# A change to a kernel

A Trainium2 kernel in raw Bass. Each change is traced through the code before it is run; then its result is given, and at the end why.

## The inputs

From the reference program:

~~~python
kernel_name = 'mk_flamingo_gated_d1_seqx_r4_15d10f'
~~~

The reference program's inputs, by name, type and shape:

~~~text
x: float32 [8, 100, 1024]
ctx_4096: float32 [8, 361, 1024]
g_xattn: float32 [1]
g_ffn: float32 [1]
L0_xattn_Wq: float32 [1024, 4096]
L0_xattn_Wk: float32 [1024, 1024]
L0_xattn_Wv: float32 [1024, 1024]
L0_xattn_Wo: float32 [4096, 1024]
L0_xattn_q_norm_w: float32 [128]
L0_xattn_k_norm_w: float32 [128]
L0_ffn_router_w: float32 [8, 1024]
L0_ffn_router_b: float32 [8]
L0_ffn_A: float32 [8, 16, 1024]
L0_ffn_Bm: float32 [8, 1024, 16]
~~~

## The kernel

This version passes the check below. Parts that the changes do not touch are left out, as marked.

~~~python
from contextlib import ExitStack
import numpy as np
import concourse.bass as bass
from concourse import mybir
F32 = mybir.dt.float32
F32R = mybir.dt.float32r
U32 = mybir.dt.uint32
ACT = mybir.ActivationFunctionType
ALU = mybir.AluOpType
AX = mybir.AxisListType
P = 128
B = 8
NQ = 100
NC = 361
NK = NC + NQ
NKE = NK + NK % 2
D = 1024
C = D // P
HD = 128
H = 32
G = 8
R = H // G
# ... lines 23 to 29 stand in the diff
TH = 2
TB = B // TH
TW = TB * NQ
E = 8
ER = 128
AE = ER + E
# ... lines 36 to 38 left out
def build(nc, x, ctxT, Wq, Wkv, Wo, AR, BmT, vecs, rows, out):
    with ExitStack() as ctx:
        def sem(name):
            return ctx.enter_context(nc.semaphore(name))
        def sb(stack, name, shape, dt=F32):
            return stack.enter_context(nc.sbuf_tensor(name, shape, dt))
        xnT_d = nc.dram_tensor("xnT_d", [B, P, C, NQ], F32).ap()
        q_d = nc.dram_tensor("q_d", [G, P, B, QW], F32).ap()
        at_d = nc.dram_tensor("at_d", [STAGES, GH, P, QW], F32).ap()
        ident = sb(ctx, "ident", [P, P])
# ... lines 49 to 66 left out
        mx = sb(ctx, "mx", [P, R])
        nm = sb(ctx, "nm", [P, R])
        rqs = sb(ctx, "rqs", [P, R])
        nrq = sb(ctx, "nrq", [P, R])
        rs = sb(ctx, "rs", [P, R])
        rr = sb(ctx, "rr", [P, R])
        with ExitStack() as a1:
            xa = sb(a1, "xa", [P, B, D])
            xT_raw = sb(a1, "xT_raw", [P, B, C, NQ])
# ... lines 76 to 84 stand in the diff
            wq_raw = sb(a2, "wq_raw", [P, 2, C, HD])
            wq_hi = sb(a2, "wq_hi", [P, 2, C, HD], F32R)
            wq_lo = sb(a2, "wq_lo", [P, 2, C, HD], F32R)
            qo = sb(a2, "qo", [P, B, R, NQ])
            sq = sb(a2, "sq", [P, TH, TW])
        with ExitStack() as b2:
            k_raw = sb(b2, "k_raw", [P, 2, KT, KW])
            v_raw = sb(b2, "v_raw", [P, 2, KT, KW])
            ksq = sb(b2, "ksq", [P, KW])
            w_raw = sb(b2, "w_raw", [P, 2, 2 * KW])
            q_raw = sb(b2, "q_raw", [P, QW])
            q_hi = sb(b2, "q_hi", [P, QW], F32R)
            q_lo = sb(b2, "q_lo", [P, QW], F32R)
            k_n = sb(b2, "k_n", [P, KT, HD])
# ... lines 99 to 102 left out
            pr = sb(b2, "pr", [P, 2, R, NK])
# ... lines 104 to 129 left out
        bst.close()
        c1 = ctx.enter_context(ExitStack())
        wo_raw = sb(c1, "wo_raw", [P, 2, R, 512])
        at_raw = sb(c1, "at_raw", [P, 2, TB, QW])
        wo_hi = sb(c1, "wo_hi", [P, 2, R, 512], F32R)
        wo_lo = sb(c1, "wo_lo", [P, 2, R, 512], F32R)
        at_hi = sb(c1, "at_hi", [P, 2, TB, QW], F32R)
# ... lines 137 to 142 stand in the diff
        tanh_done = sem("tanh_done")
        cffn_done = sem("cffn_done")
        x_in = [sem(f"x_in{b}") for b in range(B)]
# ... lines 146 to 151 left out
        xt_raw_done = sem("xt_raw_done")
        xt_hi_done = sem("xt_hi_done")
        xt_lo_done = sem("xt_lo_done")
        xnT_stored = sem("xnT_stored")
# ... lines 156 to 164 left out
        rqt_done = sem("rqt_done")
        rq_done = sem("rq_done")
        pad_done = sem("pad_done")
# ... lines 168 to 174 stand in the diff
        v_proj_done = sem("v_proj_done")
        k_raw_done = sem("k_raw_done")
        ksq_done = sem("ksq_done")
        v_raw_done = sem("v_raw_done")
# ... lines 179 to 193 left out
        mx_done = sem("mx_done")
        nm_done = sem("nm_done")
        exp_done = sem("exp_done")
# ... lines 197 to 203 left out
        ao_stored = [sem("ao_stored0"), sem("ao_stored1")]
# ... lines 205 to 237 left out
        def later(n, k):
            return not isinstance(n, int) or n >= k
        def stages(eng, stage):
            stage(0, 0, 0)
            with eng.Fori(1, 6, 2) as s:
                stage(s, 1, 0)
                stage(s + 1, 0, 0)
            stage(7, 1, 0)
            with eng.Fori(8, 13, 2) as s:
                stage(s, 0, 1)
                stage(s + 1, 1, 1)
            stage(14, 0, 1)
            stage(15, 1, 1)
        def projects(s):
            return not isinstance(s, int) or s + 1 < STAGES
# ... lines 253 to 260 stand in the diff
            sp.dma_start(rowc[:], rows).then_inc(consts_in, 16)
            for b in range(B):
                sp.dma_start(xa[0:NQ, b, :], x[b]).then_inc(x_in[b], 16)
                if b < 2:
                    sp.dma_start(wq_raw[:, b], Wq[b]).then_inc(wq_in[b], 16)
            for b in range(B):
                sp.wait_ge(xt_raw_done, b + 1)
                sp.dma_start(xnT_d[b], xT_raw[:, b]).then_inc(xnT_stored, 16)
            def queries(g):
                for i in range(R):
                    h = 4 * g + i
                    if isinstance(h, int) and h < H - 2 or not isinstance(h, int):
                        sp.wait_ge(wq_lo_done, h + 1)
                        sp.dma_start(wq_raw[:, i % 2], Wq[h + 2] if isinstance(h, int) else
                                     Wq[bass.ds(h + 2, 1)].rearrange("o p c n -> p (o c) n")).then_inc(wq_in[i % 2], 16)
                    if isinstance(g, int) and g == 0:
                        for c in (2 * i, 2 * i + 1):
                            if c >= 2:
                                sp.wait_ge(w_lo_done, c - 1)
                            sp.dma_start(wstage(c), Wkv[0, :, c]).then_inc(w_in[c % 2], 16)
                sp.wait_ge(qo_done, 8 * g + 8)
                if isinstance(g, int):
                    sp.dma_start(q_d[g], qo[:].rearrange("p b i q -> p b (i q)")).then_inc(qo_stored, 16)
                else:
# ... lines 285 to 308 stand in the diff
                    sp.wait_ge(q_lo_done, u)
                else:
                    sp.wait_ge(qo_stored, 16 * G)
                if isinstance(s, int):
                    src = q_d[half * GH + j, :, s % B]
                else:
                    src = q_d[half * GH + j, :, bass.ds(s - B * half, 1)].rearrange("p o q -> p (o q)")
                sp.dma_start(q_raw[:], src).then_inc(q_in, 16)
            def store_attn(s, j):
                u = 4 * s + j
                sp.wait_ge(ao_done, u + 1)
# ... lines 320 to 344 stand in the diff
                if later(m, 2):
                    sp.wait_ge(wo_lo_done, 2 * m - 2)
                if isinstance(gp, int):
                    g = 2 * gp + k
                    wsrc = Wo[nh, g]
                    asrc = at_g[g // GH, TB * th:TB * th + TB, g % GH].rearrange("b p q -> p b q")
                else:
                    wsrc = Wo[nh, bass.ds(2 * gp + k, 1)].rearrange("o p i n -> p (o i) n")
                    asrc = at_g[bass.ds(gp // 2, 1), TB * th:TB * th + TB, bass.ds(gp % 2 * 2 + k, 1)]\
                        .rearrange("h b o p q -> p (h b o) q")
                sp.dma_start(wo_raw[:, k], wsrc).then_inc(wo_in[k], 16)
                sp.dma_start(at_raw[:, k], asrc).then_inc(wo_in[k], 16)
            def combo(th, nh, first=0):
                if not first:
                    chunk(th, nh, 0, 0)
                    chunk(th, nh, 0, 1)
# ... lines 361 to 371 stand in the diff
                sp.dma_start(xr[0:NQ, t % 2], x[t]).then_inc(xr_in[t % 2], 16)
            def store(t):
                sp.wait_ge(x2_done, 2 * t + 2)
                sp.dma_start(out[t], x2[0:NQ, t % 2]).then_inc(x2_stored[t % 2], 16)
            sp.wait_ge(ao_stored[0], 16 * 2 * STAGES)
            sp.wait_ge(ao_stored[1], 16 * 2 * STAGES)
# ... lines 378 to 397 left out
        def _(pool):
            pool.memset(ident[:], 0.0).then_inc(pool_consts, 1)
# ... lines 400 to 439 left out
        def _(pe):
            def three(o, lh, ll, rh, rl, start, stop):
                pe.matmul(o, lh, rh, start=start, stop=False)
                pe.matmul(o, lh, rl, start=False, stop=False)
                return pe.matmul(o, ll, rh, start=False, stop=stop)
            pe.wait_ge(pool_consts, 5)
            for b in range(B):
                pe.wait_ge(xn_done, b + 1)
                if b >= 2:
                    pe.wait_ge(xt_raw_done, b - 1)
                for c in range(C):
                    bank = ps[4 + 2 * (b % 2) + c // 4]
                    mm = pe.transpose(bank[:, (c % 4) * NQ:(c % 4 + 1) * NQ], xa[0:NQ, b, c * P:(c + 1) * P],
                                      ident[0:NQ, 0:NQ])
                mm.then_inc(xt_done, 1)
            def squares(h, th, i):
# ... lines 456 to 458 left out
                for b in range(TB):
                    mm = pe.matmul(ps[4 + i % 2][0:NQ, TB * th + b:TB * th + b + 1],
                                   sq[:, th, b * NQ:(b + 1) * NQ], ones[:], start=True, stop=True)
                mm.then_inc(ss_done, 1)
            def queries(g):
                for i in range(R):
                    h = 4 * g + i
                    pe.wait_ge(wq_lo_done, h + 1)
                    for th in range(TH):
                        if isinstance(g, int) and g == 0 and i == 0:
                            pe.wait_ge(xt_lo_done, TB * (th + 1))
# ... lines 470 to 472 left out
                        for c in range(C):
                            mm = three(o, wq_hi[:, i % 2, c], wq_lo[:, i % 2, c],
                                       xT_hi[:, c, th * TW:(th + 1) * TW], xT_lo[:, c, th * TW:(th + 1) * TW],
                                       c == 0, c == C - 1)
                        mm.then_inc(q_done, 1)
# ... lines 478 to 485 left out
            def proj_chunk(s, j, half, n):
                v = 4 * s + 4 + j
                isv, cc = n // 4, 2 * (n % 4)
                if n == 0:
                    pe.wait_ge(kv_lo_done, v + 1)
                    if later(v, 1):
                        pe.wait_ge(ksq_done, v)
                if n == 4 and later(v, 1):
                    pe.wait_ge(v_raw_done, v)
# ... lines 495 to 501 stand in the diff
                    mm.then_inc(k_proj_done, 1)
                if n == 7:
                    mm.then_inc(v_proj_done, 1)
            def turn_keys(u):
                pe.wait_ge(kn_done, u + 1)
                if later(u, 1):
# ... lines 508 to 523 stand in the diff
                    pe.wait_ge(p_done, 4 * u + 4)
                a = 4 * u + t
                if later(a, 2):
# ... lines 527 to 533 stand in the diff
                if t == 0:
                    pe.wait_ge(v_lo_done, u + 1)
                    if later(u, 1):
                        pe.wait_ge(ao_done, u)
                r = ROWS[t]
                mm = three(ps[BPV][:, 0:QW], v_hi[0:r, t], v_lo[0:r, t], pT_hi[0:r, t], pT_lo[0:r, t],
                           t == 0, t == KT - 1)
                if t == KT - 1:
                    mm.then_inc(pv_done, 1)
            def slot(s, j, half, attend, project):
                u = 4 * s + j
                prev = attend and later(u, 1)
                par = (j + 1) % 2
                nhalf = 1 if isinstance(s, int) and s == B - 1 else half
# ... lines 548 to 571 stand in the diff
                c_(4)
                if attend:
                    scores(u, 2)
                if prev:
                    values(u - 1, 2)
                c_(5)
                if attend:
                    scores(u, 3)
# ... lines 580 to 588 left out
            last = 4 * STAGES - 1
# ... lines 590 to 594 left out
            def chunk(th, nh, gp, k, first=False, last=False):
                m = 16 * th + 8 * nh + 2 * gp + k
                pe.wait_ge(wo_lo_done, 2 * m + 2)
                for i in range(R):
                    for n in range(4):
                        mm = three(ps[n][:, 0:TW].rearrange("p (b q) -> p b q", b=TB),
                                   wo_hi[:, k, i, n * P:(n + 1) * P], wo_lo[:, k, i, n * P:(n + 1) * P],
                                   at_hi[:, k, :, i * NQ:(i + 1) * NQ], at_lo[:, k, :, i * NQ:(i + 1) * NQ],
                                   first and i == 0, last and i == R - 1)
                return mm
            def combo(th, nh):
# ... lines 606 to 609 left out
                for k in range(2):
                    chunk(th, nh, 0, k, first=k == 0).then_inc(wo_used, 1)
                with pe.Fori(1, G // 2 - 1) as gp:
                    for k in range(2):
                        chunk(th, nh, gp, k).then_inc(wo_used, 1)
                for k in range(2):
                    chunk(th, nh, G // 2 - 1, k, last=k == 1).then_inc(wo_used, 1)
            def turn_out(t):
# ... lines 618 to 623 left out
                for c in range(C):
                    mm = pe.transpose(ps[4 + c // 4][0:NQ, (c % 4) * P:(c % 4 + 1) * P],
                                      oT[:, c, (t % TB) * NQ:(t % TB + 1) * NQ], ident[:])
                mm.then_inc(t1_done, 1)
            def turn_y(t):
# ... lines 629 to 631 left out
                for c in range(C):
                    mm = pe.transpose(ps[6 + c // 4][:, (c % 4) * NQ:(c % 4 + 1) * NQ],
                                      y[0:NQ, t % 2, c * P:(c + 1) * P], ident[0:NQ, 0:NQ])
                mm.then_inc(t2_done, 1)
            def low_rank(t):
# ... lines 637 to 641 left out
                for c in range(C):
                    mm = pe.matmul(ps[0][0:NQ, 0:AE], yT[:, t % 2, c], ar[:, c], start=(c == 0), stop=(c == C - 1))
                mm.then_inc(ae_done, 1)
            def turn_h(t):
# ... lines 646 to 648 left out
                pe.transpose(ps[1][:, 0:NQ], hw[0:NQ], ident[0:NQ, 0:NQ]).then_inc(t3_done, 1)
# ... lines 650 to 669 left out
            pe.wait_ge(x2_done, 2 * TB)
# ... lines 671 to 674 left out
        def _(act):
            act.wait_ge(consts_in, 32)
            act.activation(gates_t[:], rowc[:, 0:2], ACT.Tanh).then_inc(tanh_done, 1)
            def wq_split(g, i):
# ... lines 679 to 682 left out
                act.activation(wq_hi[:, k], wq_raw[:, k], ACT.Copy).then_inc(wq_hi_done, 1)
            wq_split(0, 0)
            wq_split(0, 1)
            for b in range(B):
                act.wait_ge(xt_done, b + 1)
                for n in range(2):
# ... lines 689 to 694 stand in the diff
                    if c == 0:
                        act.wait_ge(xt_lo_done, B)
                        act.wait_ge(xnT_stored, 16 * B)
                elif c == 0:
                    act.wait_ge(v_proj_done, 4 * B)
                act.activation(w_hi[:, c], wstage(c) if half == 0 else w_raw[:, c % 2], ACT.Copy).then_inc(w_hi_done, 1)
            def queries(g):
                for i in range(R):
# ... lines 703 to 710 left out
                    if isinstance(g, int) and g == 0:
                        w_split(2 * i, 0)
                        w_split(2 * i + 1, 0)
            queries(0)
            with act.Fori(1, G - 1) as g:
                queries(g)
# ... lines 717 to 727 stand in the diff
            def q_split(u):
                act.wait_ge(q_in, 16 * (u + 1))
                if later(u, 1):
                    act.wait_ge(s_done, 4 * u)
                act.activation(q_hi[:], q_raw[:], ACT.Copy).then_inc(q_hi_done, 1)
            def slot(s, j, par, half, attend, project):
                u, v = 4 * s + j, 4 * s + 4 + j
                prev = attend and later(u, 1)
                def p_split(t):
                    act.wait_ge(pt_done, 4 * (u - 1) + t + 1)
                    act.activation(pT_hi[0:ROWS[t], t], ps[BPT[t % 2]][0:ROWS[t], 0:QW], ACT.Copy).then_inc(pT_hi_done, 1)
                def exps(i):
                    a = 4 * u + i
# ... lines 741 to 747 stand in the diff
                    act.activation(kT_hi[:], ps[BKT][:, 0:NKE], ACT.Copy).then_inc(kT_hi_done, 1)
# ... lines 749 to 765 stand in the diff
                        act.wait_ge(kn_done, 4 * s)
                    act.activation(k_raw[:, 1 - par, j], ps[BK][:, 0:KW], ACT.Copy).then_inc(k_raw_done, 1)
# ... lines 768 to 782 stand in the diff
                    act.wait_ge(v_raw_done, 4 * s + 4)
                    if prev:
                        act.wait_ge(pv_done, u)
                    act.activation(v_hi[:], v_raw[:, par, :, j * HD:(j + 1) * HD], ACT.Copy).then_inc(v_hi_done, 1)
                    if j + 1 < GH or projects(s):
                        q_split(u + 1)
                if project:
                    act.wait_ge(v_proj_done, v + 1)
                    if j == 0 and later(s, 1):
                        act.wait_ge(v_lo_done, 4 * s)
                    act.activation(v_raw[:, 1 - par, j], ps[BV][:, 0:KW], ACT.Copy).then_inc(v_raw_done, 1)
# ... lines 794 to 797 left out
            last = 4 * STAGES - 1
            for t in range(KT):
                act.wait_ge(pt_done, 4 * last + t + 1)
                act.activation(pT_hi[0:ROWS[t], t], ps[BPT[t % 2]][0:ROWS[t], 0:QW], ACT.Copy).then_inc(pT_hi_done, 1)
            act.wait_ge(pv_done, last + 1)
            act.wait_ge(ao_stored[1], 16 * (2 * STAGES - 1))
            act.activation(ao[:, 1], ps[BPV][:, 0:QW], ACT.Copy).then_inc(ao_done, 1)
            def chunk(th, nh, gp, k):
                m = 16 * th + 8 * nh + 2 * gp + k
                act.wait_ge(wo_in[k], 32 * (8 * th + 4 * nh + gp + 1))
                if later(m, 2):
                    act.wait_ge(wo_used, m - 1)
                act.activation(wo_hi[:, k], wo_raw[:, k], ACT.Copy).then_inc(wo_hi_done, 1)
                act.activation(at_hi[:, k], at_raw[:, k], ACT.Copy).then_inc(wo_hi_done, 1)
# ... lines 812 to 817 left out
            def accumulators(th, nh):
                act.wait_ge(wo_used, 16 * th + 8 * nh + 8)
                for n in (2, 3):
                    act.activation(oT[:, 4 * nh + n], ps[n][:, 0:TW], ACT.Copy).then_inc(oT_act, 1)
            def turned_y(t):
# ... lines 823 to 825 left out
                for n in range(2):
                    act.activation(yT[:, t % 2, 4 * n:4 * n + 4].rearrange("p c q -> p (c q)"), ps[6 + n][:, 0:4 * NQ],
                                   ACT.Copy).then_inc(yT_done, 1)
            def exps2(t):
# ... lines 830 to 832 left out
                act.activation(ex[0:NQ], top[0:NQ, 0:2], ACT.Exp, bias=ntop[0:NQ]).then_inc(ex_done, 1)
            def turned_h(t):
# ... lines 835 to 837 left out
                act.activation(hwT[:], ps[1][:, 0:NQ], ACT.Copy).then_inc(hwT_done, 1)
# ... lines 839 to 857 left out
        def _(dve):
# ... lines 859 to 863 left out
            def wq_split(k, h):
                dve.wait_ge(wq_hi_done, h + 1)
                dve.tensor_tensor(wq_lo[:, k], wq_raw[:, k], wq_hi[:, k], ALU.subtract).then_inc(wq_lo_done, 1)
            def stats(b):
                dve.wait_ge(x_in[b], 16)
                for n in range(2):
# ... lines 870 to 880 stand in the diff
            stats(0)
            for b in range(B):
                if b + 1 < B:
# ... lines 884 to 886 left out
                dve.tensor_scalar(xa[0:NQ, b], xa[0:NQ, b], mv[0:NQ, b, 0:1], rstd[0:NQ, b, 1:2],
                                  ALU.subtract, ALU.mult).then_inc(xn_done, 1)
# ... lines 889 to 894 left out
            def w_split(c, half):
                dve.wait_ge(w_hi_done, C * half + c + 1)
                src = wstage(c) if half == 0 else w_raw[:, c % 2]
                dve.tensor_tensor(w_lo[:, c], src, w_hi[:, c], ALU.subtract).then_inc(w_lo_done, 1)
# ... lines 899 to 904 left out
            def keep_rms(h, i):
                dve.wait_ge(rqt_done, h + 1)
                dst = rq[0:NQ, h] if isinstance(h, int) else rq[0:NQ, bass.ds(h, 1)].rearrange("p o b -> p (o b)")
                dve.tensor_scalar(dst, rqt[0:NQ, i % R], 1.0, None, ALU.mult).then_inc(rq_done, 1)
# ... lines 909 to 931 left out
                queries(g)
            queries(G - 1)
            mean_squares(H - 1, R - 1)
# ... lines 935 to 942 stand in the diff
            def normalise_keys(s, j, par):
                u = 4 * s + j
                dve.wait_ge(rk_done, 4 * s + 4)
                dve.wait_ge(k_raw_done, 4 * s + 4)
                if later(u, 1):
                    dve.wait_ge(kt_done, u)
                dve.tensor_tensor(k_n[:], k_raw[:, par, :, j * HD:(j + 1) * HD],
                                  rk[:, par, :, j:j + 1].to_broadcast([P, KT, HD]), ALU.mult).then_inc(kn_done, 1)
            def q_split(u):
                dve.wait_ge(q_hi_done, u + 1)
                dve.tensor_tensor(q_lo[:], q_raw[:], q_hi[:], ALU.subtract).then_inc(q_lo_done, 1)
            def query_scales(s, j, half):
                u = 4 * s + j
                if later(u, 1):
                    dve.wait_ge(exp_done, 4 * u)
                elif isinstance(u, int):
                    dve.wait_ge(rq_done, H)
                h0 = R * (half * GH + j)
                if isinstance(s, int):
                    src = rq[0:NQ, h0:h0 + R, s % B]
                else:
                    src = rq[0:NQ, h0:h0 + R, bass.ds(s - B * half, 1)].rearrange("p h o -> p (h o)")
                dve.tensor_scalar(rqs[0:NQ], src, 1.0, None, ALU.mult).then_inc(rqs_done, 1)
                dve.tensor_scalar(nrq[0:NQ], src, -1.0, None, ALU.mult).then_inc(nrq_done, 1)
            def slot(s, j, par, half, attend, project):
                u, v, w = 4 * s + j, 4 * s + 4 + j, 4 * s + 7 + j
                prev = attend and later(u, 1)
                def p_split(t):
                    dve.wait_ge(pT_hi_done, 4 * (u - 1) + t + 1)
                    dve.tensor_tensor(pT_lo[0:ROWS[t], t], ps[BPT[t % 2]][0:ROWS[t], 0:QW], pT_hi[0:ROWS[t], t],
                                      ALU.subtract).then_inc(pT_lo_done, 1)
# ... lines 974 to 980 stand in the diff
                    dve.wait_ge(mx_done, a + 1)
                    dve.tensor_tensor(nm[0:NQ, i:i + 1], mx[0:NQ, i:i + 1], nrq[0:NQ, i:i + 1], ALU.mult).then_inc(nm_done, 1)
                def scale(i):
                    a = 4 * u + i
                    dve.wait_ge(exp_done, a + 1)
                    dve.reciprocal(rr[0:NQ, i:i + 1], rs[0:NQ, i:i + 1]).then_inc(rr_done, 1)
                    dve.wait_ge(rr_done, a + 1)
# ... lines 988 to 1023 stand in the diff
                    kv_split(w, (j + 3) % 4)
# ... lines 1025 to 1036 stand in the diff
            normalise_keys(0, 0, 0)
            stages(dve, lambda s, par, half: [slot(s, j, par, half, True, projects(s)) for j in range(GH)])
            last = 4 * STAGES - 1
            for t in range(KT):
                dve.wait_ge(pT_hi_done, 4 * last + t + 1)
                dve.tensor_tensor(pT_lo[0:ROWS[t], t], ps[BPT[t % 2]][0:ROWS[t], 0:QW], pT_hi[0:ROWS[t], t],
                                  ALU.subtract).then_inc(pT_lo_done, 1)
            def chunk(th, nh, gp, k):
                m = 16 * th + 8 * nh + 2 * gp + k
                dve.wait_ge(wo_hi_done, 2 * m + 1)
                dve.tensor_tensor(wo_lo[:, k], wo_raw[:, k], wo_hi[:, k], ALU.subtract).then_inc(wo_lo_done, 1)
                dve.wait_ge(wo_hi_done, 2 * m + 2)
                dve.tensor_tensor(at_lo[:, k], at_raw[:, k], at_hi[:, k], ALU.subtract).then_inc(wo_lo_done, 1)
# ... lines 1050 to 1069 left out
            def norm(t):
# ... lines 1071 to 1074 left out
                dve.tensor_scalar(y[0:NQ, t % 2], x1[0:NQ, t % 3], mv[0:NQ, t, 0:1], mv2[0:NQ, t, 1:2],
                                  ALU.subtract, ALU.mult).then_inc(y_done, 1)
            def route(t):
# ... lines 1078 to 1087 left out
                dve.tensor_reduce(exs[0:NQ], ex[0:NQ], AX.X, ALU.add).then_inc(gate_step, 1)
# ... lines 1089 to 1135 left out
            experts(TB)
def kernel(x, ctx_4096, g_xattn, g_ffn, L0_xattn_Wq, L0_xattn_Wk, L0_xattn_Wv, L0_xattn_Wo,
           L0_xattn_q_norm_w, L0_xattn_k_norm_w, L0_ffn_router_w, L0_ffn_router_b, L0_ffn_A, L0_ffn_Bm):
# ... lines 1139 to 1147 stand in the diff
        "Wo": a(L0_xattn_Wo).reshape(G, R, HD, 2, 512).transpose(3, 0, 2, 1, 4),
        "AR": np.concatenate([a(L0_ffn_A).reshape(ER, D), a(L0_ffn_router_w)], axis=0)
                .T.reshape(C, P, AE).transpose(1, 0, 2),
        "BmT": a(L0_ffn_Bm).transpose(0, 2, 1).reshape(ER, D),
        "vecs": np.stack([a(L0_xattn_q_norm_w), a(L0_xattn_k_norm_w)], axis=1),
        "rows": np.broadcast_to(np.concatenate([a(g_xattn), a(g_ffn), a(L0_ffn_router_b),
                                                np.arange(E, dtype=np.float32)]), (P, 2 + 2 * E)),
# ... lines 1155 to 1161 left out
~~~

## The check

Each version is built for the chip and then run in the instruction-level simulator with its race detector on. The run must end, and the outputs must be finite and agree with the reference within bounds. A version can fail by a data race, a semaphore race, a deadlock, NaN or inf, wrong values, a read of memory that it has not written, or a refusal by the build. The simulator fills memory that was never written with NaN and refuses most reads of bytes that still belong to an earlier tile.

## Change 1, to the kernel above

~~~diff
--- before.py
+++ after.py
@@ -23,7 +23,9 @@
 HALVES = 2
 GH = G // HALVES
 KT = 4
-ROWS = [P, P, P, NK - 3 * P]
+ROWS = [121, 120, 120, NQ]
+OFF = [0, 121, 241, NC]
+RMAX = max(ROWS)
 QW = R * NQ
 KW = GH * HD
 STAGES = HALVES * B
@@ -76,9 +78,9 @@
         bst = ExitStack()
         w_hi = sb(bst, "w_hi", [P, C, 2 * KW], F32R)
         w_lo = sb(bst, "w_lo", [P, C, 2 * KW], F32R)
-        kv_raw = sb(bst, "kv_raw", [P, C, NK])
-        kv_hi = sb(bst, "kv_hi", [P, C, KT * P], F32R)
-        kv_lo = sb(bst, "kv_lo", [P, C, KT * P], F32R)
+        kv_raw = sb(bst, "kv_raw", [P, KT, C * RMAX])
+        kv_hi = sb(bst, "kv_hi", [P, KT, C, P], F32R)
+        kv_lo = sb(bst, "kv_lo", [P, KT, C, P], F32R)
         with ExitStack() as a2:
             xT_hi = sb(a2, "xT_hi", [P, C, B * NQ], F32R)
             xT_lo = sb(a2, "xT_lo", [P, C, B * NQ], F32R)
@@ -137,6 +139,8 @@
         at_lo = sb(c1, "at_lo", [P, 2, TB, QW], F32R)
         ps = [ctx.enter_context(nc.psum_tensor(f"bank{i}", [P, 512], F32)) for i in range(8)]
         BK, BV, BS, BPT, BPV, BKT = 0, 1, (2, 3), (4, 5), 6, 7
+        def sbank(i, last):
+            return (BS + (BK, BV))[i] if last else BS[i % 2]
         consts_in = sem("consts_in")
         pool_consts = sem("pool_consts")
         wqk_done = sem("wqk_done")
@@ -168,7 +172,7 @@
         w_in = [sem("w_in0"), sem("w_in1")]
         w_hi_done = sem("w_hi_done")
         w_lo_done = sem("w_lo_done")
-        kv_in = sem("kv_in")
+        kv_in = [sem(f"kv_in{t}") for t in range(KT)]
         kv_hi_done = sem("kv_hi_done")
         kv_lo_done = sem("kv_lo_done")
         k_proj_done = sem("k_proj_done")
@@ -253,8 +257,10 @@
         def splits(s, j):
             return not isinstance(s, int) or 4 * s + j + 7 < 4 * STAGES
         def wstage(c):
-            flat = kv_raw[:].rearrange("p c k -> p (c k)")
+            flat = kv_raw[:].rearrange("p t k -> p (t k)")
             return flat[:, (c % 2) * 2 * KW:(c % 2 + 1) * 2 * KW]
+        def raw_tile(t):
+            return kv_raw[:, t, 0:C * ROWS[t]].rearrange("p (c k) -> p c k", c=C)
         @block.sync
         def _(sp):
             sp.dma_start(qkw[:], vecs).then_inc(consts_in, 16)
@@ -285,24 +291,25 @@
                     sp.dma_start(q_d[bass.ds(g, 1)].rearrange("o p b q -> p (o b) q"),
                                  qo[:].rearrange("p b i q -> p b (i q)")).then_inc(qo_stored, 16)
             queries(0)
-            def load_kv(n):
+            def load_kv(n, t):
                 if later(n, 1):
-                    sp.wait_ge(kv_lo_done, 4 * n)
+                    sp.wait_ge(kv_lo_done, 4 * (n - 1) + t + 1)
+                dst = kv_raw[:, t, 0:C * ROWS[t]]
+                if t < KT - 1:
+                    cols = slice(C * OFF[t], C * (OFF[t] + ROWS[t]))
+                    src = ctxT[n % B, :, cols] if isinstance(n, int) else \
+                        ctxT[bass.ds(n % B, 1), :, cols].rearrange("o p k -> p (o k)")
                 else:
-                    sp.wait_ge(w_lo_done, C)
-                    sp.wait_ge(xnT_stored, 16 * B)
-                if isinstance(n, int):
-                    src, lat = ctxT[n % B], xnT_d[n % B]
-                else:
-                    src = ctxT[bass.ds(n % B, 1)].rearrange("o p c k -> p (o c) k")
-                    lat = xnT_d[bass.ds(n % B, 1)].rearrange("o p c k -> p (o c) k")
-                sp.dma_start(kv_raw[:, :, 0:NC], src).then_inc(kv_in, 16)
-                sp.dma_start(kv_raw[:, :, NC:NK], lat).then_inc(kv_in, 16)
-            load_kv(0)
+                    src = xnT_d[n % B].rearrange("p c k -> p (c k)") if isinstance(n, int) else \
+                        xnT_d[bass.ds(n % B, 1)].rearrange("o p c k -> p (o c k)")
+                sp.dma_start(dst, src).then_inc(kv_in[t], 16)
+            sp.wait_ge(w_lo_done, C)
+            sp.wait_ge(xnT_stored, 16 * B)
+            for t in range(KT):
+                load_kv(0, t)
             with sp.Fori(1, G - 1) as g:
                 queries(g)
             queries(G - 1)
-            load_kv(1)
             def load_q(s, j, half):
                 u = 4 * s + j
                 if later(u, 1):
@@ -320,25 +327,8 @@
                 dst = at_d[s, j] if isinstance(s, int) else at_d[bass.ds(s, 1), j].rearrange("o p q -> p (o q)")
                 sp.dma_start(dst, ao[:, j % 2]).then_inc(ao_stored[j % 2], 16)
             load_q(0, 0, 0)
-            def stage(s, par, half):
-                for j in range(GH):
-                    if j == 0 and isinstance(s, int) and s == B - 1:
-                        for c in range(C):
-                            if c >= 2:
-                                sp.wait_ge(w_lo_done, C + c - 1)
-                            sp.dma_start(w_raw[:, c % 2], Wkv[1, :, c]).then_inc(w_in[c % 2], 16)
-                    if j == 0 and splits(s, 1):
-                        load_kv(s + 2)
-                    if j + 1 < GH:
-                        load_q(s, j + 1, half)
-                    elif projects(s):
-                        last_of_half = isinstance(s, int) and s == B - 1
-                        load_q(s + 1, 0, 1 if last_of_half else half)
-                    if j >= 1:
-                        store_attn(s, j - 1)
-                    elif later(s, 1):
-                        store_attn(s - 1, GH - 1)
-            stages(sp, stage)
+            for t in range(KT):
+                load_kv(1, t)
             at_g = at_d.rearrange("(h b) g p q -> h b g p q", h=HALVES)
             def chunk(th, nh, gp, k):
                 m = 16 * th + 8 * nh + 2 * gp + k
@@ -361,11 +351,31 @@
                 with sp.Fori(1, G // 2) as gp:
                     chunk(th, nh, gp, 0)
                     chunk(th, nh, gp, 1)
-            sp.wait_ge(v_proj_done, 4 * STAGES)
-            sp.wait_ge(ao_stored[0], 16 * 2 * (STAGES - 1))
-            sp.wait_ge(ao_stored[1], 16 * 2 * (STAGES - 1))
-            chunk(0, 0, 0, 0)
-            chunk(0, 0, 0, 1)
+            def stage(s, par, half):
+                for j in range(GH):
+                    if j == 0 and isinstance(s, int) and s == B - 1:
+                        for c in range(C):
+                            if c >= 2:
+                                sp.wait_ge(w_lo_done, C + c - 1)
+                            sp.dma_start(w_raw[:, c % 2], Wkv[1, :, c]).then_inc(w_in[c % 2], 16)
+                    if splits(s, 1):
+                        load_kv(s + 2, j)
+                    if isinstance(s, int) and s == STAGES - 1 and j == 0:
+                        sp.wait_ge(v_proj_done, 4 * STAGES)
+                        sp.wait_ge(ao_stored[0], 32 * (B + TB))
+                        sp.wait_ge(ao_stored[1], 32 * (B + TB))
+                        chunk(0, 0, 0, 0)
+                        chunk(0, 0, 0, 1)
+                    if j + 1 < GH:
+                        load_q(s, j + 1, half)
+                    elif projects(s):
+                        last_of_half = isinstance(s, int) and s == B - 1
+                        load_q(s + 1, 0, 1 if last_of_half else half)
+                    if j >= 1:
+                        store_attn(s, j - 1)
+                    elif later(s, 1):
+                        store_attn(s - 1, GH - 1)
+            stages(sp, stage)
             sp.wait_ge(ao_done, 4 * STAGES)
             sp.dma_start(at_d[STAGES - 1, GH - 1], ao[:, 1]).then_inc(ao_stored[1], 16)
             def load_x(t):
@@ -495,7 +505,7 @@
                 for c in (cc, cc + 1):
                     if j == 0 and isv == 0:
                         pe.wait_ge(w_lo_done, C * half + c + 1)
-                    mm = three(ps[BV if isv else BK][:, 0:KW], kv_hi[:, c, j * P:(j + 1) * P], kv_lo[:, c, j * P:(j + 1) * P],
+                    mm = three(ps[BV if isv else BK][:, 0:KW], kv_hi[:, j, c], kv_lo[:, j, c],
                                w_hi[:, c, isv * KW:(isv + 1) * KW], w_lo[:, c, isv * KW:(isv + 1) * KW],
                                c == 0, c == C - 1)
                 if n == 3:
@@ -508,16 +518,21 @@
                     pe.wait_ge(kT_lo_done, u)
                 for t in range(KT):
                     r = ROWS[t] + (NKE - NK if t == KT - 1 else 0)
-                    mm = pe.transpose(ps[BKT][:, t * P:t * P + r], k_n[0:r, t, :], ident[0:r, 0:r])
+                    mm = pe.transpose(ps[BKT][:, OFF[t]:OFF[t] + r], k_n[0:r, t, :], ident[0:r, 0:r])
                 mm.then_inc(kt_done, 1)
-            def scores(u, i):
+            def scores(u, i, last=False):
                 if i == 0:
                     pe.wait_ge(kT_lo_done, u + 1)
                     pe.wait_ge(q_lo_done, u + 1)
                 a = 4 * u + i
-                if later(a, 2):
+                if last and u > 4 * (STAGES - 1):
+                    pe.wait_ge(exp_done, a - 3)
+                elif last and i >= 2:
+                    pe.wait_ge(v_raw_done, u)
+                    pe.wait_ge(ksq_done, u)
+                elif later(a, 2):
                     pe.wait_ge(exp_done, a - 1)
-                three(ps[BS[i % 2]][0:NQ, 0:NKE], q_hi[:, i * NQ:(i + 1) * NQ], q_lo[:, i * NQ:(i + 1) * NQ],
+                three(ps[sbank(i, last)][0:NQ, 0:NKE], q_hi[:, i * NQ:(i + 1) * NQ], q_lo[:, i * NQ:(i + 1) * NQ],
                       kT_hi[:], kT_lo[:], True, True).then_inc(s_done, 1)
             def turn_probs(u, par, t):
                 if t == 0:
@@ -527,7 +542,7 @@
                     pe.wait_ge(pT_lo_done, a - 1)
                 for i in range(R):
                     mm = pe.transpose(ps[BPT[t % 2]][0:ROWS[t], i * NQ:(i + 1) * NQ],
-                                      pr[0:NQ, par, i, t * P:t * P + ROWS[t]], ident[0:NQ, 0:NQ])
+                                      pr[0:NQ, par, i, OFF[t]:OFF[t] + ROWS[t]], ident[0:NQ, 0:NQ])
                 mm.then_inc(pt_done, 1)
             def values(u, t):
                 pe.wait_ge(pT_lo_done, 4 * u + t + 1)
@@ -548,24 +563,38 @@
                 def c_(n):
                     if project:
                         proj_chunk(s, j, nhalf, n)
+                if attend and not project:
+                    turn_keys(u)
+                    for i in range(R):
+                        scores(u, i, last=True)
+                    for t in range(KT + 1):
+                        if t < KT:
+                            turn_probs(u - 1, par, t)
+                        if t:
+                            values(u - 1, t - 1)
+                    return
+                new_weights = isinstance(s, int) and s == B - 1 and j == 0
+                if not new_weights:
+                    c_(0)
                 if attend:
                     turn_keys(u)
-                c_(0)
                 if prev:
                     turn_probs(u - 1, par, 0)
+                if new_weights:
+                    turn_probs(u - 1, par, 1)
+                    c_(0)
                 c_(1)
+                if prev and not new_weights:
+                    turn_probs(u - 1, par, 1)
+                c_(2)
                 if attend:
                     scores(u, 0)
                 if prev:
-                    turn_probs(u - 1, par, 1)
-                c_(2)
-                if prev:
                     values(u - 1, 0)
+                    turn_probs(u - 1, par, 2)
+                c_(3)
                 if attend:
                     scores(u, 1)
-                if prev:
-                    turn_probs(u - 1, par, 2)
-                c_(3)
                 if prev:
                     values(u - 1, 1)
                     turn_probs(u - 1, par, 3)
@@ -689,6 +718,8 @@
                     ins = act.activation(xT_raw[:, b, 4 * n:4 * n + 4].rearrange("p c q -> p (c q)"),
                                          ps[4 + 2 * (b % 2) + n][:, 0:4 * NQ], ACT.Copy)
                 ins.then_inc(xt_raw_done, 1)
+                act.wait_ge(xt_raw_done, b + 1)
+                act.activation(xT_hi[:, :, b * NQ:(b + 1) * NQ], xT_raw[:, b], ACT.Copy).then_inc(xt_hi_done, 1)
             def w_split(c, half):
                 act.wait_ge(w_in[c % 2], 16 * (C // 2 * half + c // 2 + 1))
                 if half == 0:
@@ -717,11 +748,10 @@
             queries(G - 1)
             def kv_split(n, t):
                 w = 4 * n + t
-                act.wait_ge(kv_in, 32 * (n + 1))
+                act.wait_ge(kv_in[t], 16 * (n + 1))
                 if later(w, 4):
                     act.wait_ge(v_proj_done, w - 3)
-                act.activation(kv_hi[:, :, t * P:t * P + ROWS[t]], kv_raw[:, :, t * P:t * P + ROWS[t]],
-                               ACT.Copy).then_inc(kv_hi_done, 1)
+                act.activation(kv_hi[:, t, :, 0:ROWS[t]], raw_tile(t), ACT.Copy).then_inc(kv_hi_done, 1)
             act.wait_ge(pad_done, 1)
             for t in range(3):
                 kv_split(0, t)
@@ -741,7 +771,7 @@
                     act.wait_ge(nm_done, a + 1)
                     if i == 0 and later(u, 2):
                         act.wait_ge(pt_done, 4 * (u - 1))
-                    act.activation(pr[0:NQ, j % 2, i], ps[BS[i % 2]][0:NQ, 0:NK], ACT.Exp, bias=nm[0:NQ, i:i + 1],
+                    act.activation(pr[0:NQ, j % 2, i], ps[sbank(i, not project)][0:NQ, 0:NK], ACT.Exp, bias=nm[0:NQ, i:i + 1],
                                    scale=rqs[0:NQ, i:i + 1], accum_out=rs[0:NQ, i:i + 1]).then_inc(exp_done, 1)
                 if attend:
                     act.wait_ge(kt_done, u + 1)
@@ -749,17 +779,22 @@
                 if isinstance(s, int) and s == B - 1 and j == 0:
                     for c in range(C):
                         w_split(c, 1)
-                if prev:
+                if attend and not project:
+                    exps(0)
+                    exps(1)
+                    exps(2)
                     p_split(0)
+                    exps(3)
                     p_split(1)
-                if attend:
+                    p_split(2)
+                    p_split(3)
+                if attend and project:
+                    if prev:
+                        p_split(0)
+                        p_split(1)
                     exps(0)
-                if prev:
-                    p_split(2)
-                if attend:
-                    exps(1)
-                if prev:
-                    p_split(3)
+                    if prev:
+                        p_split(2)
                 if project:
                     act.wait_ge(k_proj_done, v + 1)
                     if j == 0 and later(s, 1):
@@ -768,15 +803,17 @@
                     if later(v, 1):
                         act.wait_ge(ssk_done, v)
                     act.activation(ksq[:], ps[BK][:, 0:KW], ACT.Square, scale=float(HD) ** -0.5).then_inc(ksq_done, 1)
-                if attend:
+                if attend and project:
+                    exps(1)
+                    if prev:
+                        p_split(3)
                     exps(2)
+                    exps(3)
                 if prev:
                     act.wait_ge(pv_done, u)
                     if later(u, 3):
                         act.wait_ge(ao_stored[1 - j % 2], 16 * (2 * s + (-1, 0, 0, 1)[j]))
                     act.activation(ao[:, 1 - j % 2], ps[BPV][:, 0:QW], ACT.Copy).then_inc(ao_done, 1)
-                if attend:
-                    exps(3)
                 if splits(s, j):
                     kv_split(s + 1 if j == 0 else s + 2, (j + 3) % 4)
                 if attend:
@@ -870,11 +907,11 @@
                     dve.bn_stats(bn6[0:NQ, b % 2, n], xa[0:NQ, b, n * 512:(n + 1) * 512]).then_inc(stats_done, 1)
                 dve.wait_ge(stats_done, 2 * b + 2)
                 dve.bn_aggr(mv[0:NQ, b], bn6[0:NQ, b % 2]).then_inc(aggr_done, 1)
-            dve.memset(kv_hi[:, :, NK:KT * P].bitcast(U32), 0)
-            dve.memset(kv_lo[:, :, NK:KT * P].bitcast(U32), 0).then_inc(pad_done, 1)
+            for t in range(KT):
+                dve.memset(kv_hi[:, t, :, ROWS[t]:P].bitcast(U32), 0)
+                ins = dve.memset(kv_lo[:, t, :, ROWS[t]:P].bitcast(U32), 0)
+            ins.then_inc(pad_done, 1)
             def latent_split(b):
-                dve.wait_ge(xt_raw_done, b + 1)
-                dve.tensor_copy(xT_hi[:, :, b * NQ:(b + 1) * NQ], xT_raw[:, b]).then_inc(xt_hi_done, 1)
                 dve.wait_ge(xt_hi_done, b + 1)
                 dve.tensor_tensor(xT_lo[:, :, b * NQ:(b + 1) * NQ], xT_raw[:, b], xT_hi[:, :, b * NQ:(b + 1) * NQ],
                                   ALU.subtract).then_inc(xt_lo_done, 1)
@@ -935,8 +972,8 @@
             keep_rms(H - 2, R - 2)
             def kv_split(w, t):
                 dve.wait_ge(kv_hi_done, w + 1)
-                dve.tensor_tensor(kv_lo[:, :, t * P:t * P + ROWS[t]], kv_raw[:, :, t * P:t * P + ROWS[t]],
-                                  kv_hi[:, :, t * P:t * P + ROWS[t]], ALU.subtract).then_inc(kv_lo_done, 1)
+                dve.tensor_tensor(kv_lo[:, t, :, 0:ROWS[t]], raw_tile(t), kv_hi[:, t, :, 0:ROWS[t]],
+                                  ALU.subtract).then_inc(kv_lo_done, 1)
             for t in range(3):
                 kv_split(t, t)
             keep_rms(H - 1, R - 1)
@@ -974,7 +1011,7 @@
                 def maxima(i):
                     a = 4 * u + i
                     dve.wait_ge(s_done, a + 1)
-                    dve.tensor_reduce(mx[0:NQ, i:i + 1], ps[BS[i % 2]][0:NQ, 0:NK], AX.X, ALU.max).then_inc(mx_done, 1)
+                    dve.tensor_reduce(mx[0:NQ, i:i + 1], ps[sbank(i, not project)][0:NQ, 0:NK], AX.X, ALU.max).then_inc(mx_done, 1)
                     if i == 0:
                         dve.wait_ge(nrq_done, u + 1)
                         dve.wait_ge(rqs_done, u + 1)
@@ -988,36 +1025,46 @@
                     dve.tensor_scalar(pr[0:NQ, j % 2, i], pr[0:NQ, j % 2, i], rr[0:NQ, i:i + 1], None,
                                       ALU.mult).then_inc(p_done, 1)
                 if attend:
+                    query_scales(s, j, half)
                     dve.wait_ge(kT_hi_done, u + 1)
                     dve.tensor_tensor(kT_lo[:], ps[BKT][:, 0:NKE], kT_hi[:], ALU.subtract).then_inc(kT_lo_done, 1)
-                    query_scales(s, j, half)
                 if isinstance(s, int) and s == B - 1 and j == 0:
                     for c in range(C):
                         w_split(c, 1)
-                if prev:
-                    p_split(0)
-                if attend:
+                if attend and not project:
+                    for i in range(R):
+                        maxima(i)
+                    if j + 1 < GH:
+                        normalise_keys(s, j + 1, par)
+                    for t in range(KT):
+                        p_split(t)
+                    for i in range(R):
+                        scale(i)
+                if attend and project:
+                    if prev:
+                        p_split(0)
+                    if j + 1 < GH:
+                        normalise_keys(s, j + 1, par)
+                    if prev:
+                        p_split(1)
                     maxima(0)
-                if prev:
-                    p_split(1)
-                if attend:
+                    if prev:
+                        p_split(2)
                     maxima(1)
-                if prev:
-                    p_split(2)
-                if attend:
                     scale(0)
-                if prev:
-                    p_split(3)
-                if attend:
-                    scale(1)
+                    if prev:
+                        p_split(3)
                 if project:
                     dve.wait_ge(ksq_done, v + 1)
                     if later(v, 4):
                         dve.wait_ge(msk_done, v - 3)
                     dve.tensor_reduce(ssk[:, j], ksq[:].rearrange("p (g d) -> p g d", g=GH), AX.X, ALU.add).then_inc(ssk_done, 1)
-                if attend:
+                if attend and project:
                     maxima(2)
+                    scale(1)
                     maxima(3)
+                    if j + 1 == GH:
+                        normalise_keys(s + 1, 0, 1 - par)
                     scale(2)
                     scale(3)
                 if splits(s, j):
@@ -1025,12 +1072,8 @@
                 if attend:
                     dve.wait_ge(v_hi_done, u + 1)
                     dve.tensor_tensor(v_lo[:], v_raw[:, par, :, j * HD:(j + 1) * HD], v_hi[:], ALU.subtract).then_inc(v_lo_done, 1)
-                    if j + 1 < GH:
+                    if j + 1 < GH or projects(s):
                         q_split(u + 1)
-                        normalise_keys(s, j + 1, par)
-                    elif projects(s):
-                        q_split(u + 1)
-                        normalise_keys(s + 1, 0, 1 - par)
             for j in range(KT):
                 slot(-1, j, 1, 0, False, True)
             q_split(0)
@@ -1139,9 +1182,11 @@
     import concourse.bacc as bacc
     from concourse.bass_utils import run_bass_kernel_spmd
     a = np.asarray
+    ctxT = a(ctx_4096).transpose(0, 2, 1).reshape(B, C, P, NC).transpose(0, 2, 1, 3)
     arrays = {
         "x": a(x),
-        "ctxT": a(ctx_4096).transpose(0, 2, 1).reshape(B, C, P, NC).transpose(0, 2, 1, 3),
+        "ctxT": np.concatenate([ctxT[..., OFF[t]:OFF[t] + ROWS[t]].reshape(B, P, C * ROWS[t]) for t in range(KT - 1)],
+                               axis=-1),
         "Wq": a(L0_xattn_Wq).reshape(C, P, H, HD).transpose(2, 1, 0, 3),
         "Wkv": np.concatenate([a(w).reshape(C, P, HALVES, KW).transpose(2, 1, 0, 3)
                                for w in (L0_xattn_Wk, L0_xattn_Wv)], axis=-1),
~~~

### Trace

1. The diff, hunk by hunk.
 - Constants: `ROWS = [121, 120, 120, NQ]`, `OFF = [0, 121, 241, NC]`, `RMAX` = 121.
 - `kv_raw` becomes [P, 4, 968]; `kv_hi`/`kv_lo` become [P, 4, 8, 128].
 - `sbank`: scores banks become (2, 3, 0, 1) in the last stage.
 - `kv_in` becomes four semaphores. `wstage` and `raw_tile` view `kv_raw`.
 - SP: `load_kv(n, t)` goes per tile, and batch 1 is loaded after `load_q(0, 0, 0)`. The first two output chunks move into stage 15, j 0, with threshold 32·12.
 - PE: new operand indices, `OFF` columns, `scores(..., last)`, a new slot order and a separate last-stage slot.
 - ACT: takes over `xT_hi`; `kv_split` and the slot are reordered.
 - DVE: pad memsets per tile, `latent_split` loses its copy, the slot is reordered, and `normalise_keys`, `query_scales` move earlier.
 - Host: `ctxT` is packed per tile.

2. Shapes. 121+120+120+100 = 461 = NK. Host tile t occupies C·OFF[t] to C·(OFF[t]+ROWS[t]), laid out (c k), and `raw_tile` reads (c k). The latents give 8·100 = 800 = C·ROWS[3]. `wstage` needs 2048 floats of 3872. `load_kv(0, t)` follows `sp.wait_ge(w_lo_done, C)`, so the staged weights are consumed first.

3. Does every padded element get written? `kv_hi[:, t, :, ROWS[t]:P]` and the same for `kv_lo` cover columns 121, 120, 120 and 100 up to 128; the splits write the rest. The projection then writes all 128 rows. `turn_keys` writes 0:121, 121:241, 241:361 and 361:462, and NKE = 462, so `kT_hi` reads only written columns. Column 461 comes from row 100 of tile 3, a zero pad row, as row 77 was before. The transposes are fp32; the 2-byte pairing rule for odd counts in the Trainium skill's PSUM page does not apply.

4. Aliasing. `a1` closes before `bst` opens, so `w_hi` (32768 B) lies over `xa` and `w_lo` over `xT_raw` (25600 B). ACT now reads `xT_raw` as well. `w_split(0, 0)` still waits `xt_lo_done` 8 and `xnT_stored`, and the ACT copy comes earlier on ACT. `kv_raw` starts at 65536, above `xT_raw`'s end at 58368, so the early memsets hit nothing live. `xT_hi` starts near 113792. The `c1` operands end at 87552, below `b2`. Growth is 736 B per partition.

5. `xT_hi` on ACT. It waits `xt_raw_done` b+1 on its own copies, then increments `xt_hi_done`. DVE waits that before reading `xT_raw` and `xT_hi`, and PE waits `xt_lo_done`. The order is transitive.

6. `kv_raw` reuse. `load_kv(n, t)` waits `kv_lo_done` 4(n−1)+t+1, the split of (n−1, t).
 - n=1, t=3 needs 4, which DVE reaches in slot(−1, 0); nothing there needs a later SP item.
 - Stage s, tile j needs w = 4s+4+j: slots (s−1, 1), (s−1, 2), (s−1, 3) and (s, 0). SP is at (s, j) for each, so each was or will be reached.
 - Consumer slot (s, j≥1) uses the load issued at SP (s, j−1); j=0 uses (s−1, 3). SP at (s, j−1) blocks only on `ao_done` of slot (s, j−1).
 - s=13 loads n=15; `splits(14, 1)` is false. Each `kv_in[t]` has one load in flight, since the next waits for the previous split, so 16(n+1) is unambiguous.
 - `kv_hi` tile w%4 waits `v_proj_done` w−3, exactly the earlier user of that tile.

7. Middle slot, u=4s+j, as a deadlock test.
 - PE: c0, keys, tp0, c1, tp1, c2, scores0, values0, tp2, c3, scores1, values1, tp3, c4, scores2, values2, c5, scores3.
 - ACT: kT_hi, p0, p1, exp0, p2, k_raw/ksq, exp1, p3, exp2, exp3, ao, kv, v_hi, q, v_raw.
 - DVE: scales, kT_lo, p0, normalise, p1, max0, p2, max1, scale0, p3, ssk, max2, scale1, max3, scale2, scale3.
 - tp2 needs p0; tp3 needs p1; max0 needs scores0, after tp1; p2 on ACT follows exp0, whose `nm` is from max0; `k_proj` (c3) needs only p0 through values0 and tp2. scores2 needs exp0 and scores3 needs exp1, both issued before those points. No cycle.
 - c0 before the keys waits `kv_lo_done` v+1 (three slots back) and `ksq_done` v (previous slot).

8. Stage 7, j 0. ACT splits new weights after `kt_done`, so c0 must follow `turn_keys`. It does, through `new_weights`. tp1 there waits `pT_lo_done` 108, from the previous slot. ACT waits `v_proj_done` 32, so old weights are read out.

9. Earlier `normalise_keys`. For (s, j+1) it waits `kt_done` u+1, which `turn_keys(u)` gave. At j=3 it waits `rk_done` and `k_raw_done` 4s+8; ACT's `k_raw` and DVE's `ssk` for v=4s+7 precede it. The visible ACT slot has no `rk` work; its producer is in omitted lines and starts from `ssk_done`. Nothing printed makes it depend on later work. `query_scales` waits `exp_done` 4u, so `rqs` is not overwritten under an exp.

10. Are the last-stage bank waits too small? At u=60, `scores(60, 2)` waits `ksq_done` 60 and `scores(60, 3)` is covered by `v_raw_done` 60, but the last projection is v=63, whose values are 64. Bank 0 or 1 could still be in evacuation by these waits alone.
 - Before them, `scores(60, 0)` waits `kT_lo_done` 61. That needs `kT_hi` of slot (15, 0), which ACT issues after the slot (14, 3) copies of `k_raw`, `ksq` and `v_raw`.
 - The Trainium skill's TensorE page calls ACT strict FIFO; its PSUM page fires an engine update at completion. The passing code already relies on an increment after the second of two ACT copies to free both banks (`xt_raw_done`), so the order is one its check accepts. `kn_done` 61 also requires `k_raw_done` 64.
 Hence banks 0 and 1 are free; the weak numbers are redundant.

11. Later last slots. u=61 to 63 wait `exp_done` a−3, i.e. exp of a−4, the previous user of the same bank. u=60, i=0 and 1 wait a−1, under the alternating layout. ACT and DVE use `sbank(i, not project)`, the same bank. DVE runs four maxima, normalise, four p_splits, then scales; ACT's exp3 needs only max3, and tp0 needs `p_done` 4u from the previous slot. tp2 needs p0, reached. `values(u-1, 0)` needs `v_lo_done` u and `ao_done` u−1, both previous slot. `rs` reuse is ordered by scale(u−1) before max(u) on DVE. No cycle.

12. After stage 15, `turn_probs(63)` waits `p_done` 256, so all exps have left banks 0 to 3 before `combo` writes them.

13. Early chunks at stage 15, j 0. `v_proj_done` 64 comes from slot (14, 3), which needs `load_q(15, 0)` and the store of (14, 0), both already issued. `wo_raw` and `at_raw` occupy bytes 0 to 29184, over `w_hi` only, whose last reader is that projection. The attention data is stages 0 to 3; 384 = 24 stores per parity = 12 stages. Stores of one parity are serial, because ACT waits `ao_stored` before refilling `ao`, so partial counts cannot mix.

14. Weighing. No failing order was found. The riskiest new access is the write of banks 0 and 1 by `scores(60, 2..3)`, closed by `pe.wait_ge(kT_lo_done, u + 1)` with ACT's queue order. Residual risk lies in the omitted `rk` producer and unseen host lines. The forecast is a pass.

Verdict before the run: it passes the check (chance of passing: 85 in 100).

### Result

The version passed the check.

## Why change 1 passed

A near version deadlocked:

~~~text
DeadlockException: Deadlock detected!
simulate(): machine quiescent with 29 timeline(s) still parked — deadlock:
  core 0 I-10778: parked on SemWait { wait: SyncWait { sync_type: semaphore, id: 156, ant_name: Some("kT_hi_done"), wait_mode: sem_ge_imm, wait_value: Some(29), wait_reg: None }, receive_overhead_ns: 7 }
  core 0 I-1119: parked on SemWait { wait: SyncWait { sync_type: semaphore, id: 151, ant_name: Some("ssk_done"), wait_mode: sem_ge_reg, wait_value: None, wait_reg: Some("Pool_tmp_1116") }, receive_overhead_ns: 35 }
[cut]
~~~

From that version to this one:

~~~diff
--- before.py
+++ after.py
@@ -574,11 +574,16 @@
                             values(u - 1, t - 1)
                     return
-                c_(0)
+                new_weights = isinstance(s, int) and s == B - 1 and j == 0
+                if not new_weights:
+                    c_(0)
                 if attend:
                     turn_keys(u)
                 if prev:
                     turn_probs(u - 1, par, 0)
+                if new_weights:
+                    turn_probs(u - 1, par, 1)
+                    c_(0)
                 c_(1)
-                if prev:
+                if prev and not new_weights:
                     turn_probs(u - 1, par, 1)
                 c_(2)
~~~

The easiest place to break was the new slot order at s = 7, j = 0 (u = 28), where ACT and DVE split the second half's weights. There `c_(0)` waits `w_lo_done` at C·1 + c + 1, that is 9 and then 10. DVE produces those counts only after `dve.wait_ge(kT_hi_done, u + 1)`. ACT issues `kT_hi` and then `w_split(c, 1)` only after `act.wait_ge(kt_done, u + 1)`, and `turn_keys(28)` gives that 29th increment. So `c_(0)` must follow `turn_keys(u)` in this one slot. `if not new_weights: c_(0)` skips the early call, and the later `if new_weights:` branch issues it after the keys.

The near version called `c_(0)` unconditionally before `turn_keys(u)`. PE then waits for weights, ACT for the transposed keys, and DVE for ACT. The message shows a wait on `kT_hi_done` with value 29, which is u + 1 for u = 28. The PE and ACT waits are read from the code, since the printed part of the message is cut. The `turn_probs(u - 1, par, 1)` moved ahead of `c_(0)` waits only `pT_lo_done` 108 among the printed waits, reached in the previous slot, so it adds no cycle.

The deciding rule comes from the code: each engine runs its own stream in order, and the waits across three streams must not close a cycle.

On a chip. No chip run of this version is shown, and a pass in the simulator leaves that open.

The trace in hindsight. The forecast was right. Step 8 decided it: "c0 must follow `turn_keys`. It does, through `new_weights`", and the near run confirms it.

Step 6 is false in "blocks only on `ao_done` of slot (s, j−1)". SP there also waits `kv_lo_done` in `load_kv` and `q_lo_done` in `load_q`, and `w_lo_done` at s = 7, j = 0. Those waits close too.

Steps 9 and 12 rested partly on left-out lines, the `rk` producer and the tail after stage 15. The pass settles those doubts for the simulator, and also step 10's bank reuse, where the printed counts 60 are weaker than the 64 evacuations and order comes through `kT_lo_done` 61 and ACT's queue.

To carry over. When a projection chunk is moved ahead of the key transposes in a software-pipelined slot, trace the one slot where new weights are split, and check that the chunk's `w_lo_done` wait does not depend on the transposes now issued after it.
